# A change to a kernel

A Trainium2 kernel in raw Bass. Each change is traced through the code before it is run; then its result is given, and at the end why.

## The inputs

From the reference program:

~~~python
kernel_name = 'mk_gnn_preln_d4_gnn_r32_ca0c15'
~~~

The reference program's inputs, by name, type and shape:

~~~text
x: float32 [3125, 256]
src: int32 [53125]
dst: int32 [53125]
edge_attr_64: float32 [53125, 64]
L0_gnn_Wp1: float32 [256, 256]
L0_gnn_bp1: float32 [256]
L0_gnn_Wm1: float32 [256, 512]
L0_gnn_bm1: float32 [256]
L0_gnn_Wm2: float32 [256, 512]
L0_gnn_bm2: float32 [256]
L0_gnn_Wm3: float32 [256, 512]
L0_gnn_bm3: float32 [256]
L0_gnn_ln2_g: float32 [256]
L0_gnn_ln2_b: float32 [256]
L0_gnn_ln3_g: float32 [256]
L0_gnn_ln3_b: float32 [256]
L1_gnn_W_dis: float32 [16, 256]
L2_gnn_W1: float32 [256, 256]
L2_gnn_b1: float32 [256]
L2_gnn_W2: float32 [256, 256]
L2_gnn_b2: float32 [256]
L3_gnn_W1: float32 [320, 256]
L3_gnn_b1: float32 [256]
L3_gnn_W2: float32 [256, 256]
L3_gnn_b2: float32 [256]
L3_gnn_Wg: float32 [320, 256]
L3_gnn_bg: float32 [256]
L3_gnn_gamma: float32 [256]
L3_gnn_beta: float32 [256]
~~~

## The kernel

This version passes the check below. Parts that the changes do not touch are left out, as marked.

~~~python
import concourse.bass as bass
from concourse import mybir
from contextlib import ExitStack
N_NODES, N_EDGES, D, D_EDGE, D_Q = 3125, 53125, 256, 64, 16
P = 128
TILES = (N_NODES + P - 1) // P
ROWS = TILES * P
STEPS = 416
EDGES = P * STEPS
G = 4
GROUPS = STEPS // G
PAIRS = STEPS // 2
FIRST_PART = 12
TAB_DMAS = -(-TILES // 4)
OF_SLOT = [7, 6, 6, 6]
RING = 4
Q_FIRST = 2 * RING * G
IDX_RING = 8
BIG = 3.0e38
EPS = 1e-5
W_TAB = [D, D, D, D + D_Q, D, 2 * D]
W_STATE = [D, D, D, D + 2, D, D]
MAX, WSUM, SUM, MLP = "max", "weighted sum", "sum", "gated mlp"
KIND = [MAX, MAX, MAX, WSUM, SUM, MLP]
(M_PROJ, M_A_H, M_A_P, M_B_H, M_B_P, M_C_H, M_C_P, M_Q, M_S_H, M_S_P, M_EDGE) = range(11)
POOLED = (M_A_P, M_B_P, M_C_P, M_S_P)
BY_DVE = POOLED + (M_S_H,)
WGT_AT = {M_PROJ: 0, M_A_H: 2, M_A_P: 4, M_B_H: 6, M_B_P: 8, M_C_H: 10, M_C_P: 12, M_S_H: 14, M_S_P: 16}
BIASES = {M_PROJ: [0], M_A_H: [1], M_B_H: [2], M_C_H: [3], M_S_H: [4, 5], M_EDGE: [6, 7]}
B_CORE = 8
STAGE_W = {M_Q: D_Q, M_EDGE: 2 * D}
def build(nc, dram, out):
    f32, i32, bf16, f32r = mybir.dt.float32, mybir.dt.int32, mybir.dt.bfloat16, mybir.dt.float32r
    ALU, ACT, AX = mybir.AluOpType, mybir.ActivationFunctionType, mybir.AxisListType
    ds = bass.ds
    ctx = ExitStack()
    with ctx:
        def sb(name, shape, dt=f32):
            return ctx.enter_context(nc.sbuf_tensor(name, shape, dt))
        def sem(name):
            return ctx.enter_context(nc.semaphore(name))
        X = sb("X", [P, TILES * D])
        H = sb("H", [P, TILES * D])
        PG_W = STEPS * D_Q
        PG = sb("PG", [P, PG_W])
        RING_W = RING * G * 2 * D
        arena = sb("arena", [P, RING_W + 4272])
        state = sb("state", [P, RING * G, D + 2])
        with nc.sbuf_tensor("wgt_early", [P, 14, D], f32) as wgt_early:
# ... lines 50 to 73 left out
        Q = sb("Q", [P, TILES * D_Q])
# ... lines 75 to 96 left out
        rn = sb("rn", [P, TILES])
        def slots(at, n, w):
            return arena[:, at:at + n * w].rearrange("p (s w) -> p s w", w=w)
        ring_mlp = slots(0, RING * G, 2 * D)
        ring_wide = slots(0, RING * G, D + D_Q)
        ring_one = slots(0, RING * G, D)
        RINGS = {MAX: ring_one, SUM: ring_one, WSUM: ring_wide, MLP: ring_mlp}
        Y = arena[:, RING * G * D:RING * G * D + TILES * D]
        after = RING * G * D + TILES * D
# ... lines 106 to 108 left out
        HOT_W = P + 32
# ... lines 110 to 118 left out
        tp = [ctx.enter_context(nc.psum_tensor(f"tp{i}", [P, 512], f32)) for i in range(2)]
        mm_pair = ctx.enter_context(nc.psum_tensor("mm_pair", [P, 1024], f32))
        mm = [mm_pair[:, 0:512], mm_pair[:, 512:1024]]
        core = [ctx.enter_context(nc.psum_tensor(f"core{i}", [P, 512], f32)) for i in range(2)]
        tailT = ctx.enter_context(nc.psum_tensor("tailT", [P, 512], f32))
        tailU = ctx.enter_context(nc.psum_tensor("tailU", [P, 512], f32))
# ... lines 125 to 144 left out
        tp_ready, at_ready, mm_ready, mm_used = (sem(n) for n in ("tp_ready", "at_ready", "mm_ready", "mm_used"))
# ... lines 146 to 148 left out
        var_ready, sd_ready, norm_ready = sem("var_ready"), sem("sd_ready"), sem("norm_ready")
# ... lines 150 to 155 left out
        h_sum, h_scaled, x_sum = sem("h_sum"), sem("h_scaled"), sem("x_sum")
# ... lines 157 to 170 left out
        hT_hi, hT_lo = (attr_split[:, i, :].rearrange("p (s w) -> p s w", w=2 * P) for i in range(2))
        def weights(at, n=1):
            return wgt_early[:, at:at + n, :] if at < 14 else wgt[:, at - 14:at - 14 + n, :]
        def col(t, k, w, n=None):
            n = w if n is None else n
            return t[:, k * w:k * w + n] if isinstance(k, int) else t[:, ds(k * w, n)]
        def tile_of(t, k):
            return t[:, k:k + 1] if isinstance(k, int) else t[:, ds(k, 1)]
        def wait(eng, s, v):
            if not isinstance(v, int) or v > 0:
                eng.wait_ge(s, v)
        def wait_paced(eng, s, v):
            wait(eng, s, v)
            if not isinstance(v, int):
                eng.sem_inc(pace)
        def tiles(eng, body, peel=1, between=None):
            for k in range(4 * peel):
                body(k, k % 4)
            for first, end in ((peel, FIRST_PART // 4), (FIRST_PART // 4, TILES // 4)) if between else ((peel, TILES // 4),):
                if first == FIRST_PART // 4:
                    between()
                with eng.Fori(first, end) as r:
                    for i in range(4):
                        body(r * 4 + i, i)
            body(TILES - 1, 0)
        def groups(eng, body, unroll, after_first=None):
            for g in range(unroll):
                body(g, g)
            if after_first:
                after_first()
            with eng.Fori(1, GROUPS // unroll) as r:
                for i in range(unroll):
                    body(r * unroll + i, i)
        def consumer(m):
            return (mm_used if m in BY_DVE else out_act), TILES * sum((i in BY_DVE) == (m in BY_DVE) for i in range(m))
        Q_BASE, EDGE_BASE = consumer(M_Q)[1], consumer(M_EDGE)[1]
        def earlier(g, slot, h, lag):
            d = (h - lag) // 2
            return g * 2 + (h - lag), g + d, (slot + d) % RING, (h - lag) % 2
        def used_rows(ps, g):
            return (msg_done, g * (G // 2)) if KIND[ps] == MLP else (state_done, ps * STEPS + g * G)
        def state_rows(ps):
            t = dram["states_wide"] if W_STATE[ps] > D else dram["states"]
            return t
        @block.sync
        def _(sp):
            for c in range(5):
                sp.dma_start(X[:, :].rearrange("p (k w) -> p k w", w=D)[:, 5 * c:5 * c + 5, :],
                             dram["x"].rearrange("(k p) w -> p k w", p=P)[:, 5 * c:5 * c + 5, :]).then_inc(x_in[c], 16)
            sp.dma_start(dst_prev[:, :], dram["dst"]).then_inc(dst_in, 16)
            for row in (0, D_EDGE):
                sp.dma_start(raw_wattr[row:row + D_EDGE, :, :], dram["w_attr"]).then_inc(small_in, 16)
            sp.dma_start(weights(0, 2), dram["w_proj"]).then_inc(small_in, 16)
            for at, name in ((2, "w_l0a"), (6, "w_l0b"), (10, "w_l0c"), (14, "w_sage")):
                sp.dma_start(weights(at, 4), dram[name]).then_inc(w_in, 16)
            for t, name in ((wq[:, :, :], "w_q"), (wedge[:, :, :], "w_edge")):
                sp.dma_start(t, dram[name]).then_inc(w_in, 16)
# ... lines 228 to 232 left out
            for i in range(2 * D_Q):
                half = STEPS // 2
                sp.dma_start(dram["q_edge"][0:EDGES, :].rearrange("(p t) w -> p (t w)", t=STEPS)[:, i * half:(i + 1) * half],
                             zeros[:, 0:half]).then_inc(zero_out, 16)
            def table(ps, src, s, first):
                for k in range(0, TILES, 4):
                    n = min(4, TILES - k)
                    wait(sp, s, first + k + n)
                    sp.dma_start(dram[f"table{ps}"][k * P:(k + n) * P, 0:D].rearrange("(k p) w -> p k w", p=P),
                                 src[:, k * D:(k + n) * D].rearrange("p (k w) -> p k w", w=D)).then_inc(tab_out[ps], 16)
            idx_per = GROUPS // IDX_RING
            def load_idx(g, slot):
                piece = dram["src"][g] if isinstance(g, int) else dram["src"][ds(g, 1)].rearrange("a p k -> (a p) k")
                sp.dma_start(idx[:, slot * G:slot * G + G], piece).then_inc(idx_in[slot], 16)
            def first_indices():
                for g in range(IDX_RING):
                    load_idx(g, g)
# ... lines 250 to 252 left out
                def dump(g, slot):
                    wait(sp, state_done, ps * STEPS + g * G + G)
                    piece = rows[:, g * G * w:(g + 1) * G * w] if isinstance(g, int) else rows[:, ds(g * (G * w), G * w)]
                    sp.dma_start(piece.rearrange("p (t w) -> p t w", w=w),
                                 state[:, slot * G:slot * G + G, 0:w]).then_inc(dumped[slot], 16)
                def load_attr(g, slot):
                    piece = dram["attr"][g] if isinstance(g, int) else dram["attr"][ds(g, 1)].rearrange("a p k -> (a p) k")
                    for row in (0, D_EDGE):
                        sp.dma_start(attr_raw[row:row + D_EDGE, slot, :], piece).then_inc(attr_in[slot], 16)
# ... lines 262 to 265 left out
                def body(g, slot):
                    if lag and not (isinstance(g, int) and g + 2 > GROUPS):
                        wait(sp, attr_done, g + 1)
                        load_attr(g + 2, slot % 2)
                    if not isinstance(g, int) or g >= lag:
                        dump(g - lag, (slot - lag) % RING)
                        if not isinstance(g, int) or g - lag + IDX_RING < GROUPS:
                            wait(sp, *used_rows(ps, g - lag + 1))
                            load_idx(g - lag + IDX_RING, (slot - lag) % IDX_RING)
# ... lines 275 to 311 left out
            def edge_table(k, slot):
                wait(sp, out_act, EDGE_BASE + k + 1)
                rows = dram["table5"][k * P:(k + 1) * P, :] if isinstance(k, int) else dram["table5"][ds(k * P, P), :]
                sp.dma_start(rows, ring_mlp[:, slot, :]).then_inc(tab5_out[slot], 16)
# ... lines 316 to 357 left out
                def attr_low(g, slot):
                    wait_paced(pool, attr_hi, g + 1)
                    low = attr_split[0:D_EDGE, slot % 2, :]
                    pool.tensor_tensor(low, attr_raw[0:D_EDGE, slot % 2, :], low.bitcast(f32), ALU.subtract).then_inc(attr_done, 1)
                def body(g, slot):
                    base = (ps * per + 1) * 16
                    wait_paced(pool, idx_in[slot], base if isinstance(g, int) else (g // IDX_RING) * 16 + base)
                    if not (isinstance(g, int) and g < RING):
                        wait_paced(pool, *used_rows(ps, g - (RING - 1)))
                    rs = slot % RING
                    for i in range(G):
                        pool.indirect_dma_start(RINGS[KIND[ps]][:, rs * G + i, 0:w], None, dram[f"table{ps}"],
                                                bass.IndirectOffsetOnAxis(idx[:, slot * G + i:slot * G + i + 1], 0)
                                                ).then_inc(rows_in[rs], 16)
                    if ps == 5:
                        attr_low(g, slot)
# ... lines 374 to 410 left out
                    def add_beta(k, slot):
                        wait_paced(pool, h_norm, 5 * TILES + k + 1)
                        x = col(X, k, D)
                        pool.tensor_tensor(x, x, lnw[:, 5, :], ALU.add).then_inc(beta_added, 1)
# ... lines 415 to 418 left out
        def _(pe):
            def stage(m, ready):
                w, base = STAGE_W.get(m, D), m * TILES
                used, used_base = consumer(m)
                src = PG if m in POOLED else H
                def transposes(k, slot):
                    ready(k, slot)
                    wait(pe, at_ready, base + max(k - 1, 0))
                    if m == M_EDGE:
                        wait(pe, at_low, k - 1)
                    for c in range(2):
                        last = nc.tensor.transpose(tp[slot % 2][:, c * P:(c + 1) * P],
                                                   src[:, k * D + c * P:k * D + c * P + P], ident[:, :])
                    last.then_inc(tp_ready, 1)
                def multiply(k, slot):
                    wait(pe, at_ready, base + k + 1)
                    if k == 0 and m > 0:
                        before, before_base = consumer(m - 1)
                        wait(pe, before, before_base + TILES)
                    wait(pe, used, used_base + max(k - 1, 0))
                    o = mm[slot % 2][:, 0:w]
                    rows = BIASES.get(m, [])
                    if m == M_EDGE:
                        wait(pe, at_low, k + 1)
                        for n, (left, right) in enumerate(((hT_hi, wedge_hi), (hT_hi, wedge_lo), (hT_lo, wedge_hi))):
                            for c in range(2):
                                nc.tensor.matmul(o, left[:, slot % 2, c * P:(c + 1) * P], right[:, c, :],
                                                 start=(n == c == 0), stop=False)
                        last = nc.tensor.matmul(o, bias_rows[:, :], bias[:, rows[0] * D:(rows[-1] + 1) * D], start=False, stop=True)
                    else:
                        for c in range(2):
                            rhs = wq[:, c, :] if m == M_Q else weights(WGT_AT[m] + c)[:, 0, :]
                            last = nc.tensor.matmul(o, aT[:, slot % 2, c, :], rhs, start=(c == 0), stop=(c == 1 and not rows))
                        for n, b in enumerate(rows):
                            last = nc.tensor.matmul(o, bias_rows[:, :], bias[:, b * D:(b + 1) * D], start=False,
                                                    stop=(n == len(rows) - 1))
                    last.then_inc(mm_ready, 1)
                for k in range(TILES):
                    transposes(k, k % 4)
                    if k:
                        multiply(k - 1, (k - 1) % 4)
                multiply(TILES - 1, 0)
            def nothing(k, slot):
                pass
            def pooled(ps):
                def ready(k, slot):
                    n = OF_SLOT[slot]
                    wait(pe, pooled_in[slot], (k // 4) * 16 + 16 * (ps * n + 1))
                return ready
# ... lines 468 to 470 left out
                def body(g, slot):
                    wait(pe, hot_done, g * G + G)
                    for i in range(G):
                        row = hot[:, slot * G + i, :]
                        last = nc.tensor.matmul(o, row[:, 0:P], row[:, P:P + TILES], start=False, stop=False)
                    last.then_inc(hot_used, 1)
# ... lines 477 to 500 left out
                def attr_part(u, g, slot, h):
                    if h == 0:
                        wait(pe, attr_done, g + 1)
                    wait(pe, z_done, u)
                    for i in range(2):
                        rows = attr_split[:, slot % 2, (2 * h + i) * P:(2 * h + i + 1) * P]
                        nc.tensor.matmul(mm[i], rows, wattr_hi[:, :], start=True, stop=False)
                        last = nc.tensor.matmul(mm[i], rows, wattr_lo[:, :], start=False, stop=True)
                    last.then_inc(z_ready, 1)
                def hidden_T(u, slot, h):
                    wait(pe, z_done, u + 1)
                    wait(pe, hT_done, u - 1)
                    wait(pe, hid_low, u - 1)
                    for i in range(2):
                        for c in range(2):
                            last = nc.tensor.transpose(tp[h][:, (2 * i + c) * P:(2 * i + c + 1) * P],
                                                       ring_mlp[:, slot * G + 2 * h + i, c * P:(c + 1) * P], ident[:, :])
                    last.then_inc(hT_ready, 1)
                def core_part(u, slot, h):
                    wait(pe, hid_low, u + 1)
                    wait(pe, msg_done, u - 1)
                    for i in range(2):
                        o = core[h][:, i * D:(i + 1) * D]
                        for n, (left, right) in enumerate(((hid_hi, w2_hi), (hid_hi, w2_lo), (hid_lo, w2_hi))):
                            for c in range(2):
                                nc.tensor.matmul(o, left[:, h, (2 * i + c) * P:(2 * i + c + 1) * P], right[:, c, :],
                                                 start=(n == c == 0), stop=False)
                        last = nc.tensor.matmul(o, bias_rows[:, :], bias[:, B_CORE * D:(B_CORE + 1) * D], start=False, stop=True)
                    last.then_inc(core_ready, 1)
                def body(g, slot):
                    for h in range(2):
                        attr_part(g * 2 + h, g, slot, h)
                        for lag, part in ((1, hidden_T), (2, core_part)):
                            u, _, s, hh = earlier(g, slot, h, lag)
                            if not isinstance(u, int) or u >= 0:
                                part(u, s, hh)
# ... lines 537 to 543 left out
            pe.wait_ge(small_in, 16 * 3)
            stage(M_PROJ, lambda k, slot: wait(pe, h_norm, k + 1))
            pe.wait_ge(w_in, 16 * 12)
            stage(M_A_H, nothing)
            counts()
            tail(0)
            stage(M_A_P, pooled(0))
            stage(M_B_H, lambda k, slot: wait(pe, relu_done, k + 1))
            tail(1)
            stage(M_B_P, pooled(1))
            stage(M_C_H, lambda k, slot: wait(pe, out_dve, k + 1))
            tail(2)
            stage(M_C_P, pooled(2))
            stage(M_Q, lambda k, slot: wait(pe, h_norm, 3 * TILES + k + 1))
            tail(3)
            stage(M_S_H, lambda k, slot: wait(pe, h_norm, 4 * TILES + k + 1))
            tail(4)
            stage(M_S_P, pooled(4))
            pe.wait_ge(wedge_set, 2)
            stage(M_EDGE, lambda k, slot: wait(pe, h_norm, 5 * TILES + k + 1))
            pe.wait_ge(wattr_set, 2)
            edge_mlp()
            tail(5)
        @block.scalar
        def _(act):
            def normalised(func, src, dst, k):
                nc.scalar.activation(col(dst, k, D), col(src, k, D), func, bias=tile_of(nmr, k),
                                     scale=tile_of(rstd, k)).then_inc(h_norm, 1)
            def stage(m, output, norm=None, between=None):
                base = m * TILES
                def copy_T(k, slot):
                    wait(act, tp_ready, base + k + 1)
                    if isinstance(k, int):
                        wait(act, mm_ready, base + max(k - 1, 0))
                    else:
                        wait(act, mm_ready, base + k - 1)
                    to = hT_hi[:, slot % 2, :] if m == M_EDGE else aT[:, slot % 2, :, :].rearrange("p c n -> p (c n)")
                    nc.scalar.activation(to, tp[slot % 2][:, 0:2 * P], ACT.Copy).then_inc(at_ready, 1)
                lag = 2 if norm else 0
                if norm:
                    act.wait_ge(norm_ready, norm[0])
                def body(k, slot):
                    if norm and not (isinstance(k, int) and k >= TILES):
                        normalised(norm[1], norm[2], H, k)
                    if not isinstance(k, int) or k >= lag:
                        copy_T(k - lag, (slot - lag) % 4)
                    if output and (not isinstance(k, int) or k > lag):
                        output(k - lag - 1, (slot - lag - 1) % 4)
                tiles(act, body, between=between)
                for k in range(TILES, TILES + lag):
                    body(k, k % 4)
                if output:
                    output(TILES - 1, 0)
            def root(n, first=0, end=TILES):
                act.wait_ge(var_ready, n)
                nc.scalar.activation(sd[:, first:end], mv[:, 1, first:end], ACT.Sqrt,
                                     bias=eps_t[:, 0:1]).then_inc(sd_ready, 1)
            def normalise(n, func, src, dst):
                act.wait_ge(norm_ready, n)
                tiles(act, lambda k, slot: normalised(func, src, dst, k))
            def product_to(m, dst, func):
                def output(k, slot):
                    wait(act, mm_ready, m * TILES + k + 1)
                    nc.scalar.activation(col(dst, k, D), mm[slot % 2][:, 0:D], func).then_inc(out_act, 1)
                return output
            def relu_y(k, slot):
                wait(act, mm_used, consumer(M_A_P)[1] + k + 1)
                nc.scalar.activation(col(H, k, D), col(Y, k, D), ACT.Relu).then_inc(relu_done, 1)
            def weigh_rows():
                def body(g, slot):
                    wait(act, dot_done, g + 1)
                    wait(act, state_done, 3 * STEPS + (g - (RING - 1)) * G if not isinstance(g, int) else (3 * STEPS + (g - (RING - 1)) * G if g >= RING else 0))
                    for i in range(G):
                        s = slot * G + i
                        last = nc.scalar.activation(weighted[:, s, 0:D], ring_wide[:, s, 0:D], ACT.Copy,
                                                    scale=weighted[:, s, D:D + 1])
                        last.then_inc(wrow_done, 1)
                groups(act, body, RING)
            def edge_gates():
                def attr_high(g, slot):
                    wait(act, attr_in[slot % 2], (g - slot % 2) * 16 + 32)
                    wait(act, z_ready, g * 2 - 2)
                    nc.scalar.activation(attr_split[:, slot % 2, :], attr_raw[:, slot % 2, :], ACT.Copy).then_inc(attr_hi, 1)
                def gate(u, slot, h):
                    wait(act, z_done, u + 1)
                    z = ring_mlp[:, slot * G + 2 * h:slot * G + 2 * h + 2, D:2 * D]
                    nc.scalar.activation(z, z, ACT.Sigmoid).then_inc(sig_done, 1)
                def hidden(u, slot, h):
                    wait(act, hT_ready, u + 1)
                    wait(act, core_ready, u - 1)
                    nc.scalar.activation(hid_hi[:, h, :], tp[h][:, :], ACT.Relu).then_inc(hT_done, 1)
                attr_high(0, 0)
                def body(g, slot):
                    for h in range(2):
                        u, _, s, hh = earlier(g, slot, h, 1)
                        if not isinstance(u, int) or u >= 0:
                            gate(u, s, hh)
                            hidden(u, s, hh)
                        if h == 0:
                            attr_high(g + 1, slot + 1)
                groups(act, body, RING)
                gate(PAIRS - 1, RING - 1, 1)
                hidden(PAIRS - 1, RING - 1, 1)
            for row in (0, 32):
                act.dma_start(raw_bias[row:row + 1, :, :], dram["bias"]).then_inc(bias_in, 16)
            act.wait_ge(consts, 14)
            for row in (0, 32):
                nc.scalar.activation(bias_rows[row:row + 1, :], ones_sq[row:row + 1, :], ACT.Copy).then_inc(bias_set, 1)
            act.wait_ge(bias_in, 16 * 2)
            for row in (32, 0):
                nc.scalar.activation(bias[row:row + 1, :].rearrange("p (b w) -> p b w", w=D), raw_bias[row:row + 1, :, :],
                                     ACT.Copy).then_inc(bias_hi, 1)
            def second_part():
                root(2, FIRST_PART, TILES)
                act.wait_ge(norm_ready, 2)
            root(1, 0, FIRST_PART)
            stage(M_PROJ, product_to(M_PROJ, PG, ACT.Relu), (1, ACT.Relu, X), second_part)
            stage(M_A_H, product_to(M_A_H, Y, ACT.Copy))
            stage(M_A_P, relu_y)
            stage(M_B_H, product_to(M_B_H, Y, ACT.Copy))
            stage(M_B_P, None)
            root(3)
            normalise(3, ACT.Identity, H, H)
            stage(M_C_H, product_to(M_C_H, Y, ACT.Copy))
            stage(M_C_P, None)
            root(4)
            normalise(4, ACT.Identity, H, H)
            root(5)
            def scaled_q(k, slot):
                wait(act, mm_ready, M_Q * TILES + k + 1)
                nc.scalar.activation(col(Q, k, D_Q), mm[slot % 2][:, 0:D_Q], ACT.Copy, scale=0.25).then_inc(out_act, 1)
            stage(M_Q, scaled_q, (5, ACT.Relu, X))
            weigh_rows()
            root(6)
            normalise(6, ACT.Relu, X, H)
            stage(M_S_H, None)
            stage(M_S_P, None)
            root(7)
            def staged(k, slot):
                wait(act, mm_ready, M_EDGE * TILES + k + 1)
                if not (isinstance(k, int) and k < 4):
                    wait(act, tab5_out[slot], (k // 4) * 16)
                nc.scalar.activation(ring_mlp[:, slot, :], mm[slot % 2][:, :], ACT.Copy).then_inc(out_act, 1)
            stage(M_EDGE, staged, (7, ACT.Relu, X))
            edge_gates()
            root(8)
            normalise(8, ACT.Identity, H, H)
        @block.vector
        def _(dve):
            v = nc.vector
            steps = [0]
            def prep(ins):
                steps[0] += 1
                ins.then_inc(prep_step, 1)
                dve.wait_ge(prep_step, steps[0])
            at = {"base": 0, "n": 0}
            def chained(ins, wait=wait):
                at["n"] += 1
                ins.then_inc(node_step, 1)
                wait(dve, node_step, at["base"] + at["n"])
            def chained_once(ins):
                chained(ins)
                at["base"], at["n"] = at["base"] + 1, 0
            def moments(src, w, k):
                v.bn_stats(col(stat, k, 6), col(src, k, w, D)).then_inc(stats_done, 1)
            def pipeline(*parts):
                def body(k, slot, first=0):
                    for j, (part, done, base) in enumerate(parts):
                        if j < first or (isinstance(k, int) and k < j):
                            continue
                        if j:
                            wait(dve, parts[j - 1][1], parts[j - 1][2] + k - j + 1)
                        part(k - j, (slot - j) % 4).then_inc(done, 1)
                tiles(dve, body, peel=1 if len(parts) < 5 else 2)
                for j in range(1, len(parts)):
                    body(TILES - 1 + j, j % 4, first=j)
            def moments_of(src, w):
                return (lambda k, slot: v.bn_stats(col(stat, k, 6), col(src, k, w, D))), stats_done, 0
            norms, measured = [0], [0]
            def invert(first=0, end=TILES):
                norms[0] += 1
                measured[0] += end - first
                dve.wait_ge(stats_done, measured[0])
                s3 = stat[:, first * 6:end * 6].rearrange("p (k c) -> p k c", c=6)
                total, var = mv[:, 0, first:end], mv[:, 1, first:end]
                root, scale, shift = sd[:, first:end], rstd[:, first:end], nmr[:, first:end]
                mean_e, dev_e, mean_o, dev_o = (s3[:, :, c] for c in (1, 2, 4, 5))
                v.tensor_tensor(total, mean_e, mean_o, ALU.add).then_inc(node_step, 1)
                v.tensor_tensor(var, dev_e, dev_o, ALU.add).then_inc(node_step, 1)
                at["base"] += 2
                chained_once(v.tensor_tensor(root, mean_e, mean_o, ALU.subtract))
                chained_once(v.tensor_tensor(root, root, root, ALU.mult))
                chained_once(v.tensor_scalar(root, root, 0.25, None, ALU.mult))
                chained_once(v.scalar_tensor_tensor(out=var, in0=var, scalar=1.0 / D, in1=root,
                                                    op0=ALU.mult, op1=ALU.add))
                v.engine_nop().then_inc(var_ready, 1)
                dve.wait_ge(sd_ready, norms[0])
                chained_once(v.reciprocal(scale, root))
                v.scalar_tensor_tensor(out=shift, in0=total, scalar=-0.5, in1=scale,
                                       op0=ALU.mult, op1=ALU.mult).then_inc(norm_ready, 1)
                dve.wait_ge(norm_ready, norms[0])
            for k in range(TILES):
                if k % 5 == 0:
# ... lines 747 to 785 left out
            v.tensor_scalar(chain_sum[:, :], ident[:, :], tmp[:, 1, 0:1], None, ALU.mult).then_inc(chain_rhs, 1)
            def scan_step(ps, t, slot, t_mask, src):
                w = W_STATE[ps]
                if isinstance(t, int) and t == 0:
                    v.tensor_copy(state[:, slot, 0:w], src).then_inc(state_done, 1)
                    return
                wait(dve, state_done, ps * STEPS + t)
                mask, op0, op1 = (keep_max, ALU.add, ALU.max) if KIND[ps] == MAX else (keep_sum, ALU.mult, ALU.add)
                v.scalar_tensor_tensor(out=state[:, slot, 0:w], in0=state[:, (slot - 1) % (RING * G), 0:w],
                                       scalar=tile_of(mask, t_mask), in1=src, op0=op0, op1=op1).then_inc(state_done, 1)
            def slot_free(ps, g, slot):
                wait(dve, dumped[slot], (ps * (GROUPS // RING) + g // RING) * 16)
            def rows_there(ps, g, slot):
                wait(dve, rows_in[slot], (ps * (GROUPS // RING) + g // RING + 1) * (16 * G))
            def scan_pass(ps, beside=None):
                w = W_STATE[ps]
                def body(g, slot):
                    if ps == 0:
                        wait(dve, hot_used, g - (RING - 1) if not isinstance(g, int) else max(g - (RING - 1), 0))
                        for i in range(G):
                            row = hot[:, slot * G + i, :]
                            v.tensor_scalar(row[:, 0:P], iota_lo[:, :], tile_of(dst_lo, g * G + i), None, ALU.is_equal)
                            v.tensor_scalar(row[:, P:P + TILES], iota_hi[:, :], tile_of(dst_hi, g * G + i), None,
                                            ALU.is_equal).then_inc(hot_done, 1)
                    rows_there(ps, g, slot)
                    slot_free(ps, g, slot)
                    for i in range(G):
                        scan_step(ps, g * G + i, slot * G + i, g * G + i, RINGS[KIND[ps]][:, slot * G + i, 0:w])
# ... lines 814 to 816 left out
                def both(g, slot):
                    body(g, slot)
                    beside(g, slot)
# ... lines 820 to 842 left out
                def scans(g, slot):
                    slot_free(ps, g, slot)
                    for i in range(G):
                        wait(dve, wrow_done, g * G + i + 1)
                        scan_step(ps, g * G + i, slot * G + i, g * G + i, weighted[:, slot * G + i, :])
                def body(g, slot):
                    dots(g, slot)
                    if not (isinstance(g, int) and g == 0):
                        scans(g - 1, (slot - 1) % RING)
                groups(dve, body, RING, after_first)
                scans(GROUPS - 1, RING - 1)
            def mlp_pass():
                ps = 5
                dve.wait_ge(out_act, EDGE_BASE + TILES)
                def add(u, g, slot, h):
                    if h == 0:
                        rows_there(ps, g, slot)
                    wait(dve, z_ready, u + 1)
                    z = ring_mlp[:, slot * G + 2 * h:slot * G + 2 * h + 2, :]
                    v.tensor_tensor(z, mm_pair[:, :].rearrange("p (s w) -> p s w", w=2 * D), z, ALU.add).then_inc(z_done, 1)
                def low(u, g, slot, h):
                    wait(dve, hT_done, u + 1)
                    v.scalar_tensor_tensor(out=hid_lo[:, h, :], in0=tp[h][:, :], scalar=0.0, in1=hid_hi[:, h, :].bitcast(f32),
                                           op0=ALU.max, op1=ALU.subtract).then_inc(hid_low, 1)
                def message(u, g, slot, h):
                    s = slot * G + 2 * h
                    wait(dve, core_ready, u + 1)
                    wait(dve, sig_done, u + 1)
                    v.tensor_tensor(msg[:, h, :].rearrange("p (s w) -> p s w", w=D), core[h][:, :].rearrange("p (s w) -> p s w", w=D),
                                    ring_mlp[:, s:s + 2, D:2 * D], ALU.mult).then_inc(msg_done, 1)
                def scan(u, g, slot, h, i):
                    if h == 0 and i == 0:
                        slot_free(ps, g, slot)
                    if i == 0:
                        wait(dve, msg_done, u + 1)
                    scan_step(ps, u * 2 + i, slot * G + 2 * h + i, u * 2 + i, msg[:, h, i * D:(i + 1) * D])
                def turn(g, slot, h, first=0, last=4):
                    back = {lag: earlier(g, slot, h, lag) for lag in (1, 2, 3, 4)}
                    exists = {lag: (not isinstance(b[0], int) or b[0] >= 0) and first <= lag <= last
# ... lines 882 to 892 left out
                def body(g, slot):
                    for h in range(2):
                        turn(g, slot, h)
# ... lines 896 to 922 left out
            def pooled(ps, k, slot):
                n = OF_SLOT[slot]
                wait(dve, pooled_in[slot], (k // 4) * 16 + 16 * (ps * n + 1))
            def product(m, k):
                wait(dve, mm_ready, m * TILES + k + 1)
# ... lines 928 to 957 left out
            def sum_halves(m):
                def add(k, slot):
                    product(m, k)
                    return v.tensor_tensor(col(Y, k, D), mm[slot % 2][:, 0:D], col(Y, k, D), ALU.add)
                return add, mm_used, consumer(m)[1]
            def relu_and_add(k, slot):
                return v.scalar_tensor_tensor(out=col(H, k, D), in0=col(Y, k, D), scalar=0.0, in1=col(H, k, D),
                                              op0=ALU.max, op1=ALU.add)
            def first(k, slot):
                product(M_A_P, k)
                y = col(Y, k, D)
                v.tensor_tensor(y, mm[slot % 2][:, 0:D], y, ALU.add).then_inc(mm_used, 1)
            tiles(dve, first)
            scan_pass(1)
            tail(1)
            dve.wait_ge(w_in, 16 * 12)
            pipeline(sum_halves(M_B_P), (relu_and_add, h_sum, 0), moments_of(H, D))
            invert()
            def times_weight(row, n):
                def mult(k, slot):
                    wait(dve, h_norm, n * TILES + k + 1)
                    return v.tensor_tensor(col(H, k, D), col(H, k, D), lnw[:, row, :], ALU.mult)
                return mult
            def plus_shift(k, slot):
                return v.tensor_tensor(col(H, k, D), col(H, k, D), lnw[:, 1, :], ALU.add)
            pipeline((times_weight(0, 1), h_scaled, 0), (plus_shift, out_dve, 0))
            def shift_x(k, slot):
                return v.tensor_tensor(col(X, k, D), col(X, k, D), lnw[:, 3, :], ALU.add)
            pipeline((shift_x, x_sum, 0))
            scan_pass(2)
            tail(2)
            pipeline(sum_halves(M_C_P), (relu_and_add, h_sum, TILES), moments_of(H, D))
            invert()
            def x_plus_h(k, slot):
                return v.tensor_tensor(col(X, k, D), col(X, k, D), col(H, k, D), ALU.add)
            pipeline((times_weight(2, 2), h_scaled, TILES), (x_plus_h, x_sum, TILES), moments_of(X, D))
            invert()
            qe = PG[:, 0:STEPS * D_Q].rearrange("p (t w) -> p t w", w=D_Q)
            def spread(first, end):
                for c in range(D_Q):
                    v.tensor_tensor_scan(qe[:, first:end, c], keep_sum[:, first:end], qe[:, first:end, c], 0.0,
                                         ALU.mult, ALU.add).then_inc(qedge_scan, 1)
            def spread_rest():
                dve.wait_ge(qedge_in[1], 16 * 4)
                spread(Q_FIRST - 1, STEPS)
                dve.wait_ge(qedge_scan, 2 * D_Q)
# ... lines 1004 to 1011 left out
            inv, rr = tmp[:, 5, 0:TILES], tmp[:, 6, 0:TILES]
            def sums(g, n, at):
                return col(PG, g, 4 * w, n * w).rearrange("p (k w) -> p k w", w=w)[:, :, at:at + 1]
            def four(t, g, n):
                return col(t, g, 4, n).rearrange("p (k w) -> p k w", w=1)
            def mix(g, n, before):
                old = [(g - 1) * 4 + i for i in range(before)]
                for k in old:
                    wait(dve, mix_inv, g)
                    v.scalar_tensor_tensor(out=col(X, k, D), in0=col(PG, k, w, D), scalar=tile_of(inv, k),
                                           in1=col(X, k, D), op0=ALU.mult, op1=ALU.add).then_inc(mix_pooled, 1)
                if n:
                    for i in range(n):
                        pooled(3, g * 4 + i, i)
                    v.scalar_tensor_tensor(out=four(inv, g, n), in0=sums(g, n, D), scalar=0.01, in1=sums(g, n, D + 1),
                                           op0=ALU.add, op1=ALU.add).then_inc(mix_total, 1)
                if n:
                    wait(dve, mix_total, g + 1)
                    if not isinstance(g, int):
                        dve.sem_inc(pace)
                    v.reciprocal(four(inv, g, n), four(inv, g, n)).then_inc(mix_inv, 1)
                for k in old:
                    wait(dve, mix_pooled, k + 1)
                    wait(dve, mix_share, g)
                    v.scalar_tensor_tensor(out=col(X, k, D), in0=col(H, k, D), scalar=tile_of(rr, k),
                                           in1=col(X, k, D), op0=ALU.mult, op1=ALU.add).then_inc(x_sum, 1)
                if n:
                    wait(dve, mix_inv, g + 1)
                    v.tensor_tensor(four(rr, g, n), sums(g, n, D + 1), four(inv, g, n), ALU.mult).then_inc(mix_share, 1)
                for k in old:
                    wait(dve, x_sum, 2 * TILES + k + 1)
                    moments(X, D, k)
            mix(0, 4, 0)
            with dve.Fori(1, TILES // 4) as g:
                mix(g, 4, 4)
            mix(TILES // 4, 1, 4)
            mix(TILES // 4 + 1, 0, 1)
            invert()
            def own_half(k, slot):
                product(M_S_H, k)
                wait(dve, h_norm, 4 * TILES + k + 1)
                v.tensor_tensor(col(X, k, D), mm[slot % 2][:, 0:D], col(X, k, D), ALU.add).then_inc(mm_used, 1)
            scan_pass(4, own_half)
            tail(4)
            v.tensor_copy(wedge_hi, wedge[:, :, :]).then_inc(wedge_set, 1)
            dve.wait_ge(wedge_set, 1)
            v.tensor_tensor(wedge_lo, wedge[:, :, :], wedge_hi.bitcast(f32), ALU.subtract).then_inc(wedge_set, 1)
            dve.wait_ge(w2_in, 16)
            v.tensor_copy(w2_hi, w2[:, :, :]).then_inc(wedge_set, 1)
            dve.wait_ge(wedge_set, 3)
            v.tensor_tensor(w2_lo, w2[:, :, :], w2_hi.bitcast(f32), ALU.subtract).then_inc(wedge_set, 1)
            def sage(k, slot):
                product(M_S_P, k)
                return v.scalar_tensor_tensor(out=col(X, k, D), in0=mm[slot % 2][:, 0:D], scalar=tile_of(icnt, k),
                                              in1=col(X, k, D), op0=ALU.mult, op1=ALU.add)
            pipeline((sage, mm_used, consumer(M_S_P)[1]), moments_of(X, D))
            invert()
            def low_part(k, slot):
                wait(dve, at_ready, M_EDGE * TILES + k + 1)
                wait(dve, mm_ready, M_EDGE * TILES + k - 1)
                v.tensor_tensor(hT_lo[:, slot % 2, :], tp[slot % 2][:, 0:2 * P], hT_hi[:, slot % 2, :].bitcast(f32),
                                ALU.subtract).then_inc(at_low, 1)
            tiles(dve, low_part)
            mlp_pass()
            tail(5)
            def last_sum(k, slot):
                pooled(5, k, slot)
                return v.tensor_tensor(col(H, k, D), col(PG, k, D), col(H, k, D), ALU.add)
            pipeline((last_sum, h_sum, 2 * TILES), moments_of(H, D))
            invert()
            dve.wait_ge(beta_added, TILES)
            pipeline((times_weight(4, 6), h_scaled, 2 * TILES), (x_plus_h, out_dve, TILES))
def kernel(x, src, dst, edge_attr_64, **w):
    import numpy as np
    import concourse.bacc as bacc
    from concourse.bass_utils import run_bass_kernel_spmd
    def pad(a, n, value=0):
        a = np.asarray(a)
        return np.concatenate([a, np.full((n - a.shape[0],) + a.shape[1:], value, a.dtype)])
    def weights(*parts):
        a = np.concatenate([np.asarray(p) for p in parts], 0)
        return a.reshape(-1, P, a.shape[1]).transpose(1, 0, 2)
    w = {k: np.asarray(v) for k, v in w.items()}
# ... lines 1095 to 1115 left out
    dram = {n: nc.dram_tensor(f"in_{n}", a.shape, mybir.dt.from_np(a.dtype), kind="ExternalInput").ap()
# ... lines 1117 to 1120 left out
    for n, shape in scratch.items():
        dram[n] = nc.dram_tensor(n, shape, mybir.dt.float32, kind="Internal").ap()
    out = nc.dram_tensor("out", (N_NODES, D), mybir.dt.float32, kind="ExternalOutput").ap()
# ... lines 1124 to 1127 left out
~~~

## The check

Each version is built for the chip and then run in the instruction-level simulator with its race detector on. The run must end, and the outputs must be finite and agree with the reference within bounds. A version can fail by a data race, a semaphore race, a deadlock, NaN or inf, wrong values, a read of memory that it has not written, or a refusal by the build. The simulator fills memory that was never written with NaN and refuses most reads of bytes that still belong to an earlier tile.

## Change 1, to the kernel above

~~~diff
--- before.py
+++ after.py
@@ -11,6 +11,7 @@
 GROUPS = STEPS // G
 PAIRS = STEPS // 2
 FIRST_PART = 12
+MEASURED = FIRST_PART + 4
 TAB_DMAS = -(-TILES // 4)
 OF_SLOT = [7, 6, 6, 6]
 RING = 4
@@ -183,11 +184,11 @@
             wait(eng, s, v)
             if not isinstance(v, int):
                 eng.sem_inc(pace)
-        def tiles(eng, body, peel=1, between=None):
+        def tiles(eng, body, peel=1, between=None, at=None):
             for k in range(4 * peel):
                 body(k, k % 4)
-            for first, end in ((peel, FIRST_PART // 4), (FIRST_PART // 4, TILES // 4)) if between else ((peel, TILES // 4),):
-                if first == FIRST_PART // 4:
+            for first, end in ((peel, at // 4), (at // 4, TILES // 4)) if between else ((peel, TILES // 4),):
+                if between and first == at // 4:
                     between()
                 with eng.Fori(first, end) as r:
                     for i in range(4):
@@ -589,7 +590,7 @@
                         copy_T(k - lag, (slot - lag) % 4)
                     if output and (not isinstance(k, int) or k > lag):
                         output(k - lag - 1, (slot - lag - 1) % 4)
-                tiles(act, body, between=between)
+                tiles(act, body, between=between, at=FIRST_PART)
                 for k in range(TILES, TILES + lag):
                     body(k, k % 4)
                 if output:
@@ -598,9 +599,9 @@
                 act.wait_ge(var_ready, n)
                 nc.scalar.activation(sd[:, first:end], mv[:, 1, first:end], ACT.Sqrt,
                                      bias=eps_t[:, 0:1]).then_inc(sd_ready, 1)
-            def normalise(n, func, src, dst):
+            def normalise(n, func, src, dst, between=None):
                 act.wait_ge(norm_ready, n)
-                tiles(act, lambda k, slot: normalised(func, src, dst, k))
+                tiles(act, lambda k, slot: normalised(func, src, dst, k), between=between, at=FIRST_PART)
             def product_to(m, dst, func):
                 def output(k, slot):
                     wait(act, mm_ready, m * TILES + k + 1)
@@ -653,11 +654,13 @@
             for row in (32, 0):
                 nc.scalar.activation(bias[row:row + 1, :].rearrange("p (b w) -> p b w", w=D), raw_bias[row:row + 1, :, :],
                                      ACT.Copy).then_inc(bias_hi, 1)
-            def second_part():
-                root(2, FIRST_PART, TILES)
-                act.wait_ge(norm_ready, 2)
+            def second_part(n):
+                def roots():
+                    root(n, FIRST_PART, TILES)
+                    act.wait_ge(norm_ready, n)
+                return roots
             root(1, 0, FIRST_PART)
-            stage(M_PROJ, product_to(M_PROJ, PG, ACT.Relu), (1, ACT.Relu, X), second_part)
+            stage(M_PROJ, product_to(M_PROJ, PG, ACT.Relu), (1, ACT.Relu, X), second_part(2))
             stage(M_A_H, product_to(M_A_H, Y, ACT.Copy))
             stage(M_A_P, relu_y)
             stage(M_B_H, product_to(M_B_H, Y, ACT.Copy))
@@ -668,26 +671,26 @@
             stage(M_C_P, None)
             root(4)
             normalise(4, ACT.Identity, H, H)
-            root(5)
+            root(5, 0, FIRST_PART)
             def scaled_q(k, slot):
                 wait(act, mm_ready, M_Q * TILES + k + 1)
                 nc.scalar.activation(col(Q, k, D_Q), mm[slot % 2][:, 0:D_Q], ACT.Copy, scale=0.25).then_inc(out_act, 1)
-            stage(M_Q, scaled_q, (5, ACT.Relu, X))
+            stage(M_Q, scaled_q, (5, ACT.Relu, X), second_part(6))
             weigh_rows()
-            root(6)
-            normalise(6, ACT.Relu, X, H)
+            root(7, 0, FIRST_PART)
+            normalise(7, ACT.Relu, X, H, second_part(8))
             stage(M_S_H, None)
             stage(M_S_P, None)
-            root(7)
+            root(9)
             def staged(k, slot):
                 wait(act, mm_ready, M_EDGE * TILES + k + 1)
                 if not (isinstance(k, int) and k < 4):
                     wait(act, tab5_out[slot], (k // 4) * 16)
                 nc.scalar.activation(ring_mlp[:, slot, :], mm[slot % 2][:, :], ACT.Copy).then_inc(out_act, 1)
-            stage(M_EDGE, staged, (7, ACT.Relu, X))
+            stage(M_EDGE, staged, (9, ACT.Relu, X))
             edge_gates()
-            root(8)
-            normalise(8, ACT.Identity, H, H)
+            root(10)
+            normalise(10, ACT.Identity, H, H)
         @block.vector
         def _(dve):
             v = nc.vector
@@ -706,7 +709,7 @@
                 at["base"], at["n"] = at["base"] + 1, 0
             def moments(src, w, k):
                 v.bn_stats(col(stat, k, 6), col(src, k, w, D)).then_inc(stats_done, 1)
-            def pipeline(*parts):
+            def pipeline(*parts, between=None):
                 def body(k, slot, first=0):
                     for j, (part, done, base) in enumerate(parts):
                         if j < first or (isinstance(k, int) and k < j):
@@ -714,7 +717,7 @@
                         if j:
                             wait(dve, parts[j - 1][1], parts[j - 1][2] + k - j + 1)
                         part(k - j, (slot - j) % 4).then_inc(done, 1)
-                tiles(dve, body, peel=1 if len(parts) < 5 else 2)
+                tiles(dve, body, between=between, at=MEASURED)
                 for j in range(1, len(parts)):
                     body(TILES - 1 + j, j % 4, first=j)
             def moments_of(src, w):
@@ -990,8 +993,9 @@
             invert()
             def x_plus_h(k, slot):
                 return v.tensor_tensor(col(X, k, D), col(X, k, D), col(H, k, D), ALU.add)
-            pipeline((times_weight(2, 2), h_scaled, TILES), (x_plus_h, x_sum, TILES), moments_of(X, D))
-            invert()
+            pipeline((times_weight(2, 2), h_scaled, TILES), (x_plus_h, x_sum, TILES), moments_of(X, D),
+                     between=lambda: invert(0, FIRST_PART))
+            invert(FIRST_PART, TILES)
             qe = PG[:, 0:STEPS * D_Q].rearrange("p (t w) -> p t w", w=D_Q)
             def spread(first, end):
                 for c in range(D_Q):
@@ -1042,11 +1046,14 @@
                     wait(dve, x_sum, 2 * TILES + k + 1)
                     moments(X, D, k)
             mix(0, 4, 0)
-            with dve.Fori(1, TILES // 4) as g:
+            with dve.Fori(1, MEASURED // 4) as g:
+                mix(g, 4, 4)
+            invert(0, FIRST_PART)
+            with dve.Fori(MEASURED // 4, TILES // 4) as g:
                 mix(g, 4, 4)
             mix(TILES // 4, 1, 4)
             mix(TILES // 4 + 1, 0, 1)
-            invert()
+            invert(FIRST_PART, TILES)
             def own_half(k, slot):
                 product(M_S_H, k)
                 wait(dve, h_norm, 4 * TILES + k + 1)
~~~

### Trace

1. The diff by hunk.
 - `MEASURED = FIRST_PART + 4` = 16.
 - `tiles` takes the split point `at`; the hook fires on `between and first == at // 4`.
 - The scalar `stage` passes `at=FIRST_PART`; scalar `normalise` gains `between`.
 - `second_part(n)` becomes a factory. Roots are renumbered 1 to 10 over `var_ready`, `sd_ready`, `norm_ready`; `mv`, `sd` are cut at column 12 for M_Q and M_S_H.
 - `pipeline` gains `between`, uses `at=MEASURED`, and drops the peel of 2.
 - The X pipeline runs `invert(0, 12)` inside and `invert(12, 25)` after.
 - The `mix` loop splits at 4 with `invert(0, 12)` between, then `invert(12, 25)`.

2. Loop ranges. TILES = ceil(3125/128) = 25, so TILES // 4 = 6. On scalar the ranges are (1,3),(3,6): the peel covers 0..3, the loops 4..11 and 12..23, then tile 24. On vector they are (1,4),(4,6): 4..15 and 16..23, then 24. No tile is lost and the hook runs once. With `between=None` the tuple is `((peel, 6),)`, so `at // 4` is never evaluated and `at=None` is harmless. `MEASURED` is at module level, and the vector block's dictionary `at` does not collide with a keyword name.

3. Could losing peel 2 break a pipeline? A loop starts at k = 4 and an integer k skips parts with k < j. Five parts would need k - j = 0 at k = 4, which is legal. The printed pipelines have at most three parts. Closed for those printed; lines 928 to 957 are left out.

4. Do the norm numbers agree across the engines? Vector inverts in program order: two for M_PROJ (scalar's printed `root(1, 0, FIRST_PART)` and `second_part(2)`; the vector side lies in lines left out), 3 after M_B_P, 4 after M_C_P, 5 and 6 for X, 7 and 8 in mix, 9 after sage, 10 after last_sum. Scalar roots: 1, 2, 3, 4, 5, 6, 7, 8, 9, 10, with matching ranges at 5 to 8. `normalise(7...)`, `(9, ACT.Relu, X)` and `normalise(10...)` use the same numbers. They match.

5. Statistic counts. Before invert 5, `measured` is 25 + 25 + 25 = 75; it becomes 87. When the hook runs, bodies 0..15 have been issued, so `bn_stats` covers tiles 0..13 and 89 increments are coming. Value 87 means tiles 0..11: one in-order engine makes all the increments, and the Trainium skill's PSUM page gives VectorE a strict FIFO queue. `bn_stats` 12 and 13 write other columns than `s3` of 0..11. Invert 6 waits for 100; the drain supplies tiles up to 24.
 For mix, `Fori(1, 4)` runs g = 1, 2, 3 and `old` reaches (3-1)*4+3 = 11, so exactly 12 moments are issued. Invert 7 waits for 112 and gets 112. Invert 8 waits for 125 and gets it after the last `mix`.

6. Does the vector engine hang at invert 5? It waits `sd_ready` 5, from `root(5, 0, 12)`, which stands behind `normalise(4, ...)`. That loop waits only for `norm_ready` 4 and runs all 25 tiles without needing vector. Then `root(5)` waits `var_ready` 5, which the `engine_nop` gives before the `sd_ready` wait. No cycle.
 Next scalar enters M_Q. At k = 11 it does `normalised` 11, `copy_T(9)` and `output(8)`. `output(8)` needs `multiply(8)`, which follows `transposes(9)` on PE; that needs `h_norm` 75+10, already issued. Then `root(6, 12, 25)` waits `var_ready` 6. Vector meanwhile finishes tiles 16..24, whose `times_weight(2, 2)` waits for at most `h_norm` 75, all from `normalise(4)`. Progress holds.

7. Can `h_norm` running past 75 upset those waits? A wait for 67 is met by the 67th increment. One scalar engine makes them all, in FIFO order, and the printed lines show no clear. The meaning of each value is unchanged.

8. Is H overwritten too early in M_Q? Scalar writes H tiles 0..11 while vector still does `times_weight` and `x_plus_h` on later tiles. At the hook `x_plus_h` has been issued for 0..14 and `times_weight` for 0..15. For tile 11, `x_plus_h` completes, `x_sum` rises, `bn_stats(11)` waits for it, `stats_done` 87 is waited for, and `norm_ready` 5 follows. Tiles 12..24 are written only after `norm_ready` 6, which waits for `stats_done` 100. X 0..11 is closed by the same chain.

9. Small buffers. Invert 5 writes `mv` and `sd` columns 0..11 before scalar answers. Root 4 read and wrote them earlier, and vector waited `sd_ready` 4. `rstd` and `nmr` are read by `normalise(4)`, perhaps still running when `mv` is written. Is `rstd` overwritten under it? `reciprocal` waits `sd_ready` 5, issued on scalar behind all 25 tiles of that loop and completing after them. Closed. Invert 6 writes columns 12..24 while M_Q reads 0..11: disjoint. At invert 7, `sd_ready` 7 follows the whole M_Q stage and `weigh_rows`.

10. Mix. Scalar reaches `root(7, 0, 12)` after `weigh_rows`, whose printed waits are `dot_done` and pass-3 `state_done`; dots and weighted_pass are partly left out, but that pass precedes mix on vector. `normalise(7)` then writes H 0..11; the last mix reads of these are ordered by `x_sum` 50+k+1 before `moments`, then `stats_done` 112, then `norm_ready` 7. Later mix trips touch H and X from tile 12 on. `root(8)` needs the rest of mix, which waits on `pooled_in` and its own counters. Those pooled loads always had to precede `h_norm` 101, so no queue can have them behind it. `own_half` still waits `h_norm` 100+k+1.

11. Who acts earlier on `h_norm` now? PE starts M_S_H transposes into `tp`, and `multiply(0)` waits `at_ready`, which scalar gives only after all of `normalise(7)`. Mix uses no PSUM. `table` reads only four finished H tiles per wait. Gathers for passes 3 and 4 need a whole table, hence all 25 tiles and both halves. Early `Q` writes wait `mm_ready` of M_Q, after the M_C_P matmuls on PE. The sync and pool gating lines for these passes are left out.

12. `node_step`: `at["base"]` is advanced in Python once per invert, outside every `Fori`; neither `pipeline` nor `mix` touches that semaphore. The counts stay exact. `mix` still takes g from 1 to 5 in loops, so `mix_inv`, `mix_share` and `pace` see the same totals.

13. Weighing. No fault was found in counts, order, ranges or shapes. The riskiest new access is scalar overwriting H tiles 0..11 while vector still works on H; `dve.wait_ge(stats_done, measured[0])` before `norm_ready`, with the `x_sum` wait before each `bn_stats`, closes it. Remaining doubt lies in unseen sync and pool waits. The forecast is a pass.

Verdict before the run: it passes the check (chance of passing: 88 in 100).

### Result

The version passed the check.

## Why change 1 passed

A near version deadlocked:

~~~text
DeadlockException: Deadlock detected!
simulate(): machine quiescent with 22 timeline(s) still parked — deadlock:
  core 0 I-1386: parked on SemWait { wait: SyncWait { sync_type: semaphore, id: 157, ant_name: Some("out_act"), wait_mode: sem_ge_imm, wait_value: Some(126), wait_reg: None }, receive_overhead_ns: 0 }
  core 0 I-14154: parked on SemWait { wait: SyncWait { sync_type: semaphore, id: 162, ant_name: Some("sd_ready"), wait_mode: sem_ge_imm, wait_value: Some(10), wait_reg: None }, receive_overhead_ns: 7 }
[cut]
~~~

From that version to this one:

~~~diff
--- before.py
+++ after.py
@@ -571,5 +571,5 @@
                 nc.scalar.activation(col(dst, k, D), col(src, k, D), func, bias=tile_of(nmr, k),
                                      scale=tile_of(rstd, k)).then_inc(h_norm, 1)
-            def stage(m, output, norm=None, between=None, at=FIRST_PART):
+            def stage(m, output, norm=None, between=None):
                 base = m * TILES
                 def copy_T(k, slot):
@@ -591,5 +591,5 @@
                     if output and (not isinstance(k, int) or k > lag):
                         output(k - lag - 1, (slot - lag - 1) % 4)
-                tiles(act, body, between=between, at=at)
+                tiles(act, body, between=between, at=FIRST_PART)
                 for k in range(TILES, TILES + lag):
                     body(k, k % 4)
@@ -681,5 +681,6 @@
             normalise(7, ACT.Relu, X, H, second_part(8))
             stage(M_S_H, None)
-            stage(M_S_P, None, between=lambda: root(9, 0, FIRST_PART), at=MEASURED)
+            stage(M_S_P, None)
+            root(9)
             def staged(k, slot):
                 wait(act, mm_ready, M_EDGE * TILES + k + 1)
@@ -687,8 +688,8 @@
                     wait(act, tab5_out[slot], (k // 4) * 16)
                 nc.scalar.activation(ring_mlp[:, slot, :], mm[slot % 2][:, :], ACT.Copy).then_inc(out_act, 1)
-            stage(M_EDGE, staged, (9, ACT.Relu, X), second_part(10))
+            stage(M_EDGE, staged, (9, ACT.Relu, X))
             edge_gates()
-            root(11)
-            normalise(11, ACT.Identity, H, H)
+            root(10)
+            normalise(10, ACT.Identity, H, H)
         @block.vector
         def _(dve):
@@ -1071,6 +1072,6 @@
                 return v.scalar_tensor_tensor(out=col(X, k, D), in0=mm[slot % 2][:, 0:D], scalar=tile_of(icnt, k),
                                               in1=col(X, k, D), op0=ALU.mult, op1=ALU.add)
-            pipeline((sage, mm_used, consumer(M_S_P)[1]), moments_of(X, D), between=lambda: invert(0, FIRST_PART))
-            invert(FIRST_PART, TILES)
+            pipeline((sage, mm_used, consumer(M_S_P)[1]), moments_of(X, D))
+            invert()
             def low_part(k, slot):
                 wait(dve, at_ready, M_EDGE * TILES + k + 1)
~~~

The easiest break is scalar waiting on a product while vector waits on the scalar root behind it. In M_Q, scalar reaches `root(6, FIRST_PART, TILES)` only after `output(8)`. `multiply(8)` waits on `at_ready`, on `h_norm` through `transposes(9)`, and on `out_act`; its matmuls read `wq`. Scalar supplies all three counts for tiles already done; vector is asked only in `multiply(0)`, for the M_C_P `mm_used` count, which it makes before invert 4. At `normalise(7...)` scalar waits on no product at all.

M_EDGE is different: `multiply` has `wait(pe, at_low, k + 1)`, and vector gives `at_low` in `tiles(dve, low_part)`, behind the inverts. The passing version keeps `root(9)` before `stage(M_EDGE, staged, (9, ACT.Relu, X))` and one `invert()` before `low_part`.

The near version put root 10 inside M_EDGE, after `output(8)`. Scalar stops already at `output(0)`, in trip k = 3, needing `mm_ready` 251. PE needs `at_low` 1. Vector is parked in `invert(FIRST_PART, TILES)` on `sd_ready` 10, the printed wait. `out_act` 126 is EDGE_BASE 125 + 1: likely `edge_table(0)`, waiting for the first staged tile.

The rule comes from the code: a split root may stand only where nothing before it on scalar needs later vector work.

The trace in hindsight. The forecast was right. Step 6 decided it: it followed scalar through `output(8)` to PE and found inputs already issued, though it left out `multiply`'s `at_ready` and `out_act` waits, both scalar-fed, and its `mm_used` wait at k = 0, met by earlier vector work.

Step 12 is false in "advanced in Python once per invert": `invert` has `at["base"] += 2` and five `chained_once` calls, so six advances adding 7. Step 11 is false in "reads only four finished H tiles per wait": `n = min(4, TILES - k)` gives 1 at k = 24.

Steps 3, 10 and 11 leaned on left-out lines and on the sync and pool gating. For the simulator, the pass settles those doubts; a chip run is not run.

To carry over. When a normalisation is split so that its second root sits inside a matmul stage, check whether a product awaited before that root needs vector work issued after the second invert, as `at_low` does in M_EDGE and nothing does in M_Q.
